# A change to a kernel

A Trainium2 kernel in Tile for eight cores. Each change is traced through the code before it is run; then its result is given, and at the end why.

## The inputs

From the reference program:

~~~python
kernel_name = 'mk_seq_preln_d1_jaxref_r4_00af31'
~~~

The reference program's inputs, by name, type and shape, before any split over the cores:

~~~text
L0_attn_x: bfloat16 [4, 2048, 256]
L0_attn_Wq: bfloat16 [256, 256]
L0_attn_bq: bfloat16 [256]
L0_attn_Wk: bfloat16 [256, 256]
L0_attn_bk: bfloat16 [256]
L0_attn_Wv: bfloat16 [256, 256]
L0_attn_bv: bfloat16 [256]
L0_attn_Wo: bfloat16 [256, 256]
L0_attn_bo: bfloat16 [256]
L0_ffn_W_r: bfloat16 [256, 256]
L0_ffn_W_k: bfloat16 [256, 256]
L0_ffn_W_v: bfloat16 [256, 256]
L0_ffn_mu_r: bfloat16 [256]
L0_ffn_mu_k: bfloat16 [256]
~~~

## The kernel

This version passes the check below.

~~~python
import contextlib
import numpy as np
import concourse.bass as bass
from concourse import mybir
from concourse.masks import make_identity
F32 = mybir.dt.float32
BF16 = mybir.dt.bfloat16
ACT = mybir.ActivationFunctionType
ALU = mybir.AluOpType
AX = mybir.AxisListType
E = 256
H = 16
N = 2048
NQ = 128
NT = 8
NB = 16
HORDER = (0, 2, 4, 6, 1, 3, 5, 7, 8, 10, 12, 14, 9, 11, 13, 15)
STAND_IN = 52.0
def input_shard_spec():
    return {"L0_attn_x": (("core_a", "core_b"), None, None)}
def kernel(tc, ins, outs):
    nc = tc.nc
    x = ins["L0_attn_x"]
    out = outs[0]
    pid = nc.sync.partition_id()
    half = nc.sync.snap(pid % 2)
    own = nc.sync.snap((pid % 2) * 1024)
    pe_half = nc.tensor.snap((nc.tensor.partition_id() % 2) * 128)
    halo = nc.sync.snap(2047 - (pid % 2) * 1024)
    with contextlib.ExitStack() as st:
        cst = st.enter_context(tc.tile_pool(name="cst", bufs=1))
        wk = st.enter_context(tc.tile_pool(name="wk", bufs=2))
        pools = {}
        def psum(name, bufs=1):
            cm = tc.psum_pool(name=name, bufs=bufs, reuse_waits="tile")
            pools[name] = (cm, cm.__enter__())
        def psum_close(name):
            pools.pop(name)[0].__exit__(None, None, None)
        def pt(name, dt, shape=None, tag=None):
            shape = shape or [128, 512 if dt == F32 else 1024]
            return pools[name][1].tile(shape, dt, name=tag or name, tag=tag or name)
        nc.scalar.preload_act_table(ACT.Exp)
        x_sb = cst.tile([128, NB, E], BF16, name="x_sb")
        xq = cst.tile([128, NT, E], BF16, name="xq")
        wnat = {}
        for w in ("L0_attn_Wk", "L0_attn_Wq", "L0_attn_Wv", "L0_attn_Wo", "L0_ffn_W_r", "L0_ffn_W_k", "L0_ffn_W_v"):
            wnat[w] = cst.tile([128, 2, E], BF16, name="n_" + w)
        def load_w(eng, w):
            eng.dma_start(out=wnat[w][:], in_=ins[w][:, :].rearrange("(o p) f -> p o f", p=128))
        xv = x[0, :, :].rearrange("(h b p) f -> p b h f", h=2, p=128)
        def load_x(b0):
            nc.sync.dma_start(out=x_sb[:, b0:b0 + 2, :], in_=xv[:, b0 // 2, :, :])
        def load_xh(b0, nb, h):
            nc.sync.dma_start(out=x_sb[:, b0:b0 + nb, :].rearrange("p (b h) f -> p b h f", h=2)[:, :, h, :],
                              in_=xv[:, b0 // 2:(b0 + nb) // 2, h, :])
        ident = cst.tile([128, 128], BF16, name="ident")
        make_identity(nc, ident[:])
        zt = cst.tile([128, 512], BF16, name="zt")
        nc.vector.memset(zt[:], 0.0)
        load_x(0)
        load_x(2)
        load_w(nc.scalar, "L0_attn_Wk")
        load_w(nc.scalar, "L0_attn_Wq")
        cols = cst.tile([128, 3, 2], BF16, name="cols")
        def load_col(k, vn):
            nc.gpsimd.dma_start(out=cols[:, k, :], in_=ins[vn][:].rearrange("(c p) -> p c", p=128),
                                allow_slow_non_contiguous=True)
        mhalf = cst.tile([128, 4], F32, name="mhalf")
        nc.gpsimd.memset(mhalf[:], -0.5)
        v_aug = cst.tile([128, NB, H, 17], BF16, name="v_aug")
        nc.gpsimd.memset(v_aug[:, :, :, 16:17], 1.0)
        load_col(0, "L0_attn_bq")
        chan = np.arange(128)
        par = (chan // 16) % 2
        hm = np.zeros((128, 8), np.float32)
        hm[chan, chan // 16] = 1.0
        ptab = nc.inline_tensor(np.concatenate([np.stack([1 - par, par], 1), hm], 1).astype(np.float32),
                                name="ptab")
        pm = cst.tile([128, 10], F32, name="pm")
        hmask = pm[:, 2:10]
        load_x(4)
        load_x(6)
        nc.sync.dma_start(out=pm[:], in_=ptab[:, :])
        load_w(nc.scalar, "L0_attn_Wv")
        bv_bc = cst.tile([128, E], BF16, name="bv_bc")
        bo_bc = cst.tile([128, E], BF16, name="bo_bc")
        nc.sync.dma_start(out=bv_bc[:], in_=ins["L0_attn_bv"][:].partition_broadcast(128))
        load_xh(8, 8, 0)
        load_xh(8, 8, 1)
        nc.sync.dma_start(out=xq[:], in_=x[0, bass.ds(own, 1024), :].rearrange("(b p) f -> p b f", p=128))
        hx = cst.tile([1, E], BF16, name="hx")
        nc.sync.dma_start(out=hx[:], in_=x[0, bass.ds(halo, 1), :])
        for w in ("L0_attn_Wo", "L0_ffn_W_r", "L0_ffn_W_k", "L0_ffn_W_v"):
            load_w(nc.sync, w)
        nc.sync.dma_start(out=bo_bc[:], in_=ins["L0_attn_bo"][:].partition_broadcast(128))
        table = nc.inline_tensor(np.array([[0.0], [1.0]], np.float32), name="half_table")
        halff = cst.tile([1, 1], F32, name="halff")
        nc.sync.dma_start(out=halff[:], in_=table[bass.ds(half, 1), :])
        wq = cst.tile([128, 2, 2, 2, 128], BF16, name="wq")
        nc.vector.memset(wq[:], 0.0)
        ones = cst.tile([128, 1], BF16, name="ones")
        rec_all = cst.tile([128, NT, H], F32, name="rec_all")
        rec_h = cst.tile([H, 1], F32, name="rec_h")
        yT = cst.tile([128, 2, NT * NQ + 1], BF16, name="yT")
        NP = 8
        pbuf = [cst.tile([128, 3 * 512], BF16, name=f"pbuf{i}") for i in range(NP)]
        bias_q = cst.tile([128, 2, 2], F32, name="bias_q")
        mu = cst.tile([128, 2, 2], F32, name="mu")
        mu1 = cst.tile([128, 2, 2], F32, name="mu1")
        xb = cst.tile([128, NT, E], F32, name="xb")
        wkT = cst.tile([128, 2, E], BF16, name="wkT")
        wvT = cst.tile([128, 2, E], BF16, name="wvT")
        woT = cst.tile([128, 2, E], BF16, name="woT")
        wrA = cst.tile([128, 2, E], BF16, name="wrA")
        wrB = cst.tile([128, 2, E], BF16, name="wrB")
        wkA = cst.tile([128, 2, E], BF16, name="wkA")
        wkB = cst.tile([128, 2, E], BF16, name="wkB")
        wv2 = cst.tile([128, 2, E], BF16, name="wv2")
        def wt_psum(w, bank):
            for ih in range(2):
                for oh in range(2):
                    nc.tensor.transpose(bank[:, ih * 256 + oh * 128: ih * 256 + oh * 128 + 128],
                                        wnat[w][:, oh, ih * 128:(ih + 1) * 128], ident[:])
            return bank[:, 0:512].rearrange("p (i o) -> p i o", i=2)
        def mbank(dt):
            return pt("m", dt)
        def warm(dst, k):
            for _ in range(k):
                nc.tensor.matmul(dst, lhsT=zt[:, 0:128], rhs=zt[:, 0:dst.shape[-1]], start=True, stop=True)
        def bn(src, npart=128, cnt=[0]):
            cnt[0] += 1
            bs = wk.tile([128, 6], F32, name="bs", tag="bs", bufs=8)
            nc.vector.bn_stats(out=bs[:npart], in_=src)
            return bs
        def rstd(var, n, npart, rs):
            ve = wk.tile([128, 4], F32, name="ve", tag="ve", bufs=4)
            nc.vector.tensor_scalar(out=ve[:npart, :n], in0=var, scalar1=1e-5, scalar2=None, op0=ALU.add)
            nc.gpsimd.tensor_tensor(out=rs, in0=ve[:npart, :n], in1=mhalf[:npart, :n], op=ALU.pow)
        def ln_apply(dst, src, mean, rs):
            nc.vector.tensor_scalar(out=dst, in0=src, scalar1=mean, scalar2=rs, op0=ALU.subtract, op1=ALU.mult)
        kT = cst.tile([128, 2, N], BF16, name="kT")
        qT = cst.tile([128, 2, 2, NT * NQ], BF16, name="qT")
        xnT = cst.tile([128, 2, N], BF16, name="xnT")
        xn_all = cst.tile([128, NB, E], BF16, name="xn_all")
        mv_all = cst.tile([128, NB, 2], F32, name="mv_all")
        rs_all = cst.tile([128, NB], F32, name="rs_all")
        nmr = cst.tile([128, NB], F32, name="nmr")
        bst = {}
        def stats(b):
            bst[b] = bn(x_sb[:, b, :])
        def aggr(b):
            nc.vector.bn_aggr(out=mv_all[:, b, :], in_=bst[b][:])
        def blk_rstd(b0, n):
            rstd(mv_all[:, b0:b0 + n, 1], n, 128, rs_all[:, b0:b0 + n])
        def v_apply(b):
            ln_apply(xn_all[:, b, :], x_sb[:, b, :], mv_all[:, b, 0:1], rs_all[:, b:b + 1])
        def blk_nmr(b0, n):
            sl = slice(b0, b0 + n)
            nc.vector.scalar_tensor_tensor(out=nmr[:, sl], in0=mv_all[:, sl, 0], scalar=-1.0, in1=rs_all[:, sl],
                                           op0=ALU.mult, op1=ALU.mult)
        def p_apply(b):
            nc.gpsimd.tensor_scalar(out=xn_all[:, b, :], in0=x_sb[:, b, :], scalar1=rs_all[:, b:b + 1],
                                    scalar2=nmr[:, b:b + 1], op0=ALU.mult, op1=ALU.add)
        def blk_tr(b0, n, bank, eng="dve"):
            for b in range(n):
                for i in range(2):
                    nc.tensor.transpose(bank[:, i * n * 128 + b * 128: i * n * 128 + b * 128 + 128],
                                        xn_all[:, b0 + b, i * 128:(i + 1) * 128], ident[:])
            dst = xnT[:, :, b0 * 128:(b0 + n) * 128]
            src = bank[:, 0:2 * n * 128].rearrange("p (i c) -> p i c", i=2)
            if eng == "act":
                nc.scalar.copy(dst, src)
            else:
                nc.vector.tensor_copy(dst, src)
        def half_k(G, b0, n, bank, eng="dve"):
            nc_ = n * 128
            for i in range(2):
                nc.tensor.matmul(bank[:, 0:nc_], lhsT=wkT[:, i, G * 128:(G + 1) * 128],
                                 rhs=xnT[:, i, b0 * 128:b0 * 128 + nc_], start=(i == 0), stop=(i == 1))
            dst = kT[:, G, b0 * 128:b0 * 128 + nc_]
            if eng == "act":
                nc.scalar.copy(dst, bank[:, 0:nc_])
            elif eng == "both":
                nc.scalar.copy(dst[:, 0:nc_ // 2], bank[:, 0:nc_ // 2])
                nc.vector.tensor_copy(dst[:, nc_ // 2:], bank[:, nc_ // 2:nc_])
            else:
                nc.vector.tensor_copy(dst, bank[:, 0:nc_])
        def quad_k(qd, G, bank):
            half_k(G, 4 * qd, 4, bank)
        def pair_v(kb, bank):
            for u in range(2):
                for i in range(2):
                    nc.tensor.matmul(bank[:, u * 256:(u + 1) * 256],
                                     lhsT=xnT[:, i, (kb + u) * 128:(kb + u + 1) * 128],
                                     rhs=wvT[:, i, :], start=(i == 0), stop=(i == 1))
            nc.vector.tensor_tensor(
                out=v_aug[:, kb:kb + 2, :, 0:16],
                in0=bank[:, 0:512].rearrange("p (u h d) -> p u h d", u=2, h=H),
                in1=bv_bc[:, :].rearrange("p (h d) -> p h d", h=H).unsqueeze(1).to_broadcast([128, 2, H, 16]),
                op=ALU.add)
        def q_mm(t, e, G, dst):
            for i in range(2):
                nc.tensor.matmul(dst, lhsT=wq[:, i, e, G, :], rhs=xnT[:, i, bass.ds(pe_half + 2 * t * NQ, NQ)],
                                 start=(i == 0), stop=(i == 1))
        def q_proj(t, e, bq):
            for G in range(2):
                q_mm(t, e, G, bq[:, G * NQ:(G + 1) * NQ])
            nc.vector.tensor_tensor(
                out=qT[:, e, :, t * NQ:(t + 1) * NQ], in0=bq[:, 0:2 * NQ].rearrange("p (g c) -> p g c", g=2),
                in1=bias_q[:, e, :].unsqueeze(2).to_broadcast([128, 2, NQ]), op=ALU.add)
        units = [(t, kq, h) for t in range(NT) for kq in range(4) for h in HORDER]
        chunks = [units[i:i + 3] for i in range(0, len(units), 3)]
        NC = len(chunks)
        acc = {}
        stile = {}
        def emit_s(n):
            ch = chunks[n]
            s = stile[n] = pt("s", F32, [128, 3, 512])
            for i in range(4):
                for u, (t, kq, h) in enumerate(ch):
                    G, j, e = h // 8, (h % 8) // 2, h % 2
                    kb = 4 * kq + i
                    nc.tensor.matmul(s[:, u, i * NQ:(i + 1) * NQ],
                                     lhsT=kT[32 * j:32 * j + 32, G, kb * 128:(kb + 1) * 128],
                                     rhs=qT[32 * j:32 * j + 32, e, G, t * NQ:(t + 1) * NQ],
                                     start=True, stop=True)
        def emit_exp(n):
            p_ = pbuf[n % NP]
            nu = len(chunks[n])
            nc.scalar.activation(out=p_[:, 0:nu * 512], in_=stile[n][:, 0:nu, :].rearrange("p u c -> p (u c)"),
                                 func=ACT.Exp, bias=-STAND_IN)
        def emit_pv(n):
            p_ = pbuf[n % NP]
            done = []
            for u, (t, kq, h) in enumerate(chunks[n]):
                first = kq == 0 and h == HORDER[0]
                last = kq == 3 and h == HORDER[-1]
                if first:
                    acc[t] = pt("a", F32)
                for i in range(4):
                    o = (u * 4 + i) * NQ
                    nc.tensor.matmul(acc[t][:, h * 17:(h + 1) * 17], lhsT=p_[:, o:o + 128],
                                     rhs=v_aug[:, 4 * kq + i, h, :], start=first and i == 0, stop=last and i == 3,
                                     skip_group_check=True)
                if last:
                    normalise(t)
                    done.append(t)
            return done
        hs_ = {}
        def warm_acc(k):
            a = acc[max(acc)]
            for _ in range(2 * k):
                nc.tensor.matmul(a[:, 272:512], lhsT=zt[:, 0:128], rhs=zt[:, 0:240], start=False, stop=False,
                                 skip_group_check=True)
        def normalise(t):
            a3 = acc[t][:, 0:H * 17].rearrange("p (h c) -> p h c", h=H)
            nc.vector.reciprocal(rec_all[:, t, :], a3[:, :, 16])
            hs = hs_[t] = wk.tile([128, E], BF16, name="hs", tag="hs")
            nc.vector.tensor_tensor(out=hs[:].rearrange("p (h d) -> p h d", h=H), in0=a3[:, :, 0:16],
                                    in1=rec_all[:, t, :].unsqueeze(2).to_broadcast([128, H, 16]), op=ALU.mult)
        def post(t):
            T = {}
            c0 = t * NQ + 1
            tail = t == NT - 1
            def bank(dt, tag):
                return pt("tl", dt, tag=tag) if tail else mbank(dt)
            def s1():
                bt = bank(BF16, "u0")
                hT = T["hT"] = wk.tile([128, 2, NQ], BF16, name="hT", tag="hT")
                for i in range(2):
                    nc.tensor.transpose(bt[:, i * 128:i * 128 + NQ], hs_[t][:, i * 128:(i + 1) * 128], ident[:])
                nc.vector.tensor_copy(hT[:], bt[:, 0:256].rearrange("p (i c) -> p i c", i=2))
            def s2():
                bo, hT = bank(F32, "u1"), T["hT"]
                for i in range(2):
                    nc.tensor.matmul(bo[:, 0:256], lhsT=hT[:, i, :], rhs=woT[:, i, :], start=(i == 0), stop=(i == 1))
                x1 = T["x1"] = wk.tile([128, E], F32, name="x1", tag="x1", bufs=3)
                nc.vector.tensor_tensor(out=x1[:], in0=bo[:, 0:256], in1=xb[:, t, :], op=ALU.add)
                bs = bn(x1[:])
                mv = T["mv"] = wk.tile([128, 2], F32, name="mv2", tag="mv2")
                rs = T["rs"] = wk.tile([128, 1], F32, name="rs2", tag="rs2")
                nc.vector.bn_aggr(out=mv[:], in_=bs[:])
                rstd(mv[:, 1:2], 1, 128, rs[:])
            def s3():
                y = T["y"] = wk.tile([128, E], BF16, name="y", tag="y")
                for i in range(2 if tail else 1):
                    sl = slice(128 * i, 128 * i + 128) if tail else slice(0, E)
                    ln_apply(y[:, sl], T["x1"][:, sl], T["mv"][:, 0:1], T["rs"][:, 0:1])
            def s4():
                y = T["y"]
                if tail:
                    for i in range(2):
                        bt = pt("tl", BF16, tag=("u2", "u3")[i])
                        nc.tensor.transpose(bt[:, 0:NQ], y[:, i * 128:(i + 1) * 128], ident[:])
                        (nc.vector.tensor_copy, nc.scalar.copy)[i](yT[:, i, c0:c0 + NQ], bt[:, 0:NQ])
                    return
                bt = mbank(BF16)
                for i in range(2):
                    nc.tensor.transpose(bt[:, i * 128:i * 128 + NQ], y[:, i * 128:(i + 1) * 128], ident[:])
                nc.vector.tensor_copy(yT[:, :, c0:c0 + NQ], bt[:, 0:256].rearrange("p (i c) -> p i c", i=2))
            def s5(o):
                bk = bank(F32, ("u4", "u5")[o])
                for q, (wA, sh) in enumerate(((wkB, 0), (wkA, 1))):
                    for i in range(2):
                        nc.tensor.matmul(bk[:, 0:NQ], lhsT=wA[:, i, o * 128:(o + 1) * 128],
                                         rhs=yT[:, i, c0 - 1 + sh:c0 - 1 + sh + NQ],
                                         start=(q == 0 and i == 0), stop=(q == 1 and i == 1))
                if o == 0:
                    T["ka"] = wk.tile([128, 2, NQ], BF16, name="ka", tag="ka")
                u_ = wk.tile([128, NQ], F32, name="u_", tag="u_")
                if tail and o == 1:
                    nc.scalar.activation(out=u_[:], in_=bk[:, 0:NQ], func=ACT.Relu)
                else:
                    nc.vector.tensor_scalar(out=u_[:], in0=bk[:, 0:NQ], scalar1=0.0, scalar2=None, op0=ALU.max)
                nc.vector.tensor_tensor(out=T["ka"][:, o, :], in0=u_[:], in1=u_[:], op=ALU.mult)
            def s6(q):
                if q == 0:
                    T["br"] = bank(F32, "u0")
                wA, sh = ((wrB, 0), (wrA, 1))[q]
                for i in range(2):
                    nc.tensor.matmul(T["br"][:, 0:256], lhsT=yT[:, i, c0 - 1 + sh:c0 - 1 + sh + NQ], rhs=wA[:, i, :],
                                     start=(q == 0 and i == 0), stop=(q == 1 and i == 1))
            def s7():
                th = T["th"] = wk.tile([128, E], F32, name="th", tag="th")
                nc.scalar.activation(out=th[:], in_=T["br"][:, 0:256], func=ACT.Tanh, scale=0.5)
            def s8():
                bv, ka = bank(F32, "u1"), T["ka"]
                for o in range(2):
                    nc.tensor.matmul(bv[:, 0:256], lhsT=ka[:, o, :], rhs=wv2[:, o, :], start=(o == 0), stop=(o == 1))
                mm = wk.tile([128, E], F32, name="mm", tag="mm")
                nc.vector.scalar_tensor_tensor(out=mm[:], in0=T["th"][:], scalar=1.0, in1=bv[:, 0:256],
                                               op0=ALU.add, op1=ALU.mult)
                ob = T["ob"] = cst.tile([128, E], BF16, name=f"ob{t}")
                nc.vector.tensor_tensor(out=ob[:], in0=mm[:], in1=T["x1"][:], op=ALU.add)
            def s9():
                ob = T["ob"]
                ev = cst.tile([128, 8, E], BF16, name=f"ev{t}")
                with tc.collective(replica_groups=[list(range(8))], shared_outs=[ev[:]], sems=1) as cc:
                    (recv,) = cc.sems
                    inc = cc.remote_dma_broadcast_einops(ev[:], ob[:], remote_sem=recv, repeat="R p f -> S p R f")
                    cc.wait_inc(recv, inc, acquire=[ev[:]])
                ov = out[:, :, :].rearrange("b n f -> (b n) f").rearrange("(r n) f -> n r f", r=8)
                nc.sync.dma_start(out=ov[t * NQ:(t + 1) * NQ], in_=ev[:])
            d = 7 if t == 0 else 0
            return [(1, s1), (2, s2), (4, s3), (5, s4), (8 + d, lambda: s5(0)), (9 + d, lambda: s5(1)), (10 + d, lambda: s6(0)),
                    (11 + d, lambda: s6(1)), (12 + d, s7), (13 + d, s8), (14 + d, s9)]
        X = {}
        def h_q():
            b = mbank(F32)
            for G in range(2):
                for e in range(2):
                    for i in range(2):
                        nc.tensor.matmul(b[:, G:G + 1], lhsT=wq[:, i, e, G, :], rhs=xnT[:, i, N - 1:N],
                                         start=(e == 0 and i == 0), stop=(e == 1 and i == 1))
            qh = wk.tile([128, 2], F32, name="qh", tag="qh", bufs=1)
            nc.vector.scalar_tensor_tensor(out=qh[:], in0=cols[:, 0, :], scalar=4.0, in1=b[:, 0:2], op0=ALU.mult, op1=ALU.add)
            X["qd"] = wk.tile([128, 2, 8], BF16, name="qd", tag="qd", bufs=1)
            for G in range(2):
                nc.vector.tensor_scalar(out=X["qd"][:, G, :], in0=hmask, scalar1=qh[:, G:G + 1],
                                        scalar2=None, op0=ALU.mult)
        def h_s(part):
            if part == 0:
                X["s"] = mbank(F32)
            b = X["s"]
            for kb in range(8 * part, 8 * part + 8):
                for G in range(2):
                    nc.tensor.matmul(b[:, kb * 16 + G * 8:kb * 16 + G * 8 + 8], lhsT=kT[:, G, kb * 128:(kb + 1) * 128],
                                     rhs=X["qd"][:, G, :], start=True, stop=True)
        def h_exp():
            X["p"] = wk.tile([128, NB, H], BF16, name="ph", tag="ph", bufs=1)
            nc.scalar.activation(out=X["p"][:].rearrange("p k h -> p (k h)"), in_=X["s"][:, 0:256], func=ACT.Exp,
                                 bias=-STAND_IN)
        def h_pv(part):
            if part == 0:
                X["o"] = mbank(F32)
            b = X["o"]
            for kb in range(4 * part, 4 * part + 4):
                nc.tensor.matmul(b[0:H, 0:272], lhsT=X["p"][:, kb, :], rhs=v_aug[:, kb, :, :].rearrange("p h c -> p (h c)"),
                                 start=(kb == 0), stop=(kb == NB - 1))
            if part < 3:
                return
            o3 = b[0:H, 0:272].rearrange("p (h c) -> p h c", h=H)
            dg = wk.tile([H, H], F32, name="dg", tag="dg", bufs=1)
            nc.vector.tensor_tensor(out=dg[:], in0=o3[:, :, 16], in1=ident[0:H, 0:H], op=ALU.mult)
            nc.vector.tensor_reduce(out=rec_h[:], in_=dg[:], axis=AX.X, op=ALU.add)
            nc.vector.reciprocal(rec_h[:], rec_h[:])
            X["h"] = wk.tile([H, H, 16], BF16, name="hh", tag="hh", bufs=1)
            nc.vector.scalar_tensor_tensor(out=X["h"][:], in0=o3[:, :, 0:16], scalar=rec_h[:, 0:1],
                                           in1=ident[0:H, 0:H].unsqueeze(2).to_broadcast([H, H, 16]), op0=ALU.mult, op1=ALU.mult)
        def h_c():
            b = mbank(F32)
            for i in range(2):
                nc.tensor.matmul(b[:, i:i + 1], lhsT=X["h"][:, 8 * i:8 * i + 8, :].rearrange("p h d -> p (h d)"),
                                 rhs=ones[0:H, 0:1], start=True, stop=True)
            X["hc"] = wk.tile([128, 2], BF16, name="hc", tag="hc", bufs=1)
            nc.vector.tensor_copy(X["hc"][:], b[:, 0:2])
        def h_o():
            b = mbank(F32)
            for i in range(2):
                nc.tensor.matmul(b[0:1, 0:256], lhsT=X["hc"][:, i:i + 1], rhs=woT[:, i, :], start=(i == 0), stop=(i == 1))
            x1 = X["x1"] = wk.tile([1, E], F32, name="x1h", tag="x1h", bufs=1)
            nc.vector.tensor_tensor(out=x1[:], in0=b[0:1, 0:256], in1=bo_bc[0:1, :], op=ALU.add)
            nc.vector.tensor_tensor(out=x1[:], in0=x1[:], in1=hx[:], op=ALU.add)
            bs = bn(x1[:], 1)
            mv = X["mv"] = wk.tile([1, 2], F32, name="mvh", tag="mvh", bufs=1)
            rs = X["rs"] = wk.tile([1, 1], F32, name="rsh", tag="rsh", bufs=1)
            nc.vector.bn_aggr(out=mv[:], in_=bs[0:1])
            rstd(mv[:, 1:2], 1, 1, rs[:])
        def h_y():
            y = X["y"] = wk.tile([1, E], BF16, name="yh", tag="yh", bufs=1)
            ln_apply(y[:], X["x1"][:], X["mv"][:, 0:1], X["rs"][:, 0:1])
            X["m"] = wk.tile([1, 1], BF16, name="hf", tag="hf", bufs=1)
            nc.vector.tensor_copy(X["m"][:], halff[:])
        def h_t():
            b = mbank(F32)
            for i in range(2):
                nc.tensor.matmul(b[:, i:i + 1], lhsT=X["y"][:, i * 128:(i + 1) * 128], rhs=X["m"][:], start=True, stop=True)
            nc.vector.tensor_copy(yT[:, :, 0:1], b[:, 0:2].unsqueeze(2))
        ET = mybir.EngineType
        late = {}
        early = {}
        def later(n, f):
            late.setdefault(n, []).append(f)
        def w_late(k):
            a = wt_psum(("L0_attn_Wo", "L0_ffn_W_r", "L0_ffn_W_k", "L0_ffn_W_v")[k], mbank(BF16))
            if k == 0:
                nc.vector.tensor_copy(woT[:], a)
            elif k == 3:
                nc.vector.tensor_scalar(out=wv2[:], in0=a, scalar1=0.5, scalar2=None, op0=ALU.mult)
            else:
                A, B = ((wrA, wrB), (wkA, wkB))[k - 1]
                for i in range(2):
                    nc.vector.tensor_scalar(out=A[:, i, :], in0=a[:, i, :], scalar1=mu[:, k - 1, i:i + 1], scalar2=None, op0=ALU.mult)
                    nc.vector.tensor_scalar(out=B[:, i, :], in0=a[:, i, :], scalar1=mu1[:, k - 1, i:i + 1], scalar2=None, op0=ALU.mult)
        with tc.manual_schedule(engines={ET.PE, ET.Activation, ET.DVE, ET.Pool}):
            psum("pro")
            pro = {k: pt("pro", dt, tag=k) for k, dt in (("bq", F32), ("wm", F32), ("wk", BF16), ("wq", BF16), ("ra", BF16),
                                                         ("rb", BF16), ("ka", F32), ("wv", BF16))}
            wmt = pro["wm"]
            nc.tensor.matmul(wmt[:, 0:128], lhsT=zt[:, 0:128], rhs=zt[:, bass.ds(pe_half, 128)], start=True, stop=True)
            warm(wmt[:], 5)
            for b0 in (0, 2):
                stats(b0)
                stats(b0 + 1)
                aggr(b0)
                aggr(b0 + 1)
                blk_rstd(b0, 2)
            a = wt_psum("L0_attn_Wk", pro["wk"])
            nc.scalar.copy(wkT[:], a)
            a = wt_psum("L0_attn_Wq", pro["wq"])
            for e in range(2):
                nc.scalar.mul(wq[:, :, e, :, :].rearrange("p i G (j e d) -> p i (G j) e d", e=2, d=16)[:, :, :, e, :],
                              a.rearrange("p i (m e d) -> p i m e d", e=2, d=16)[:, :, :, e, :], 4.0)
            v_apply(0)
            v_apply(1)
            v_apply(2)
            v_apply(3)
            warm(wmt[:], 2)
            blk_tr(0, 2, pro["ra"], "act")
            for e in range(2):
                nc.vector.tensor_scalar(out=bias_q[:, e, :], in0=cols[:, 0, :], scalar1=pm[:, e:e + 1], scalar2=4.0,
                                        op0=ALU.mult, op1=ALU.mult)
            stats(4)
            blk_tr(2, 2, pro["rb"], "dve")
            half_k(0, 0, 2, pro["ka"], "act")
            bq = pro["bq"]
            q_mm(0, 0, 0, bq[:, 0:NQ])
            q_mm(0, 1, 0, bq[:, 2 * NQ:3 * NQ])
            nc.vector.tensor_scalar(out=qT[:, 0, 0, 0:NQ], in0=bq[:, 0:NQ], scalar1=bias_q[:, 0, 0:1], scalar2=None, op0=ALU.add)
            half_k(0, 2, 2, pt("pro", F32, tag="wm"), "both")
            a = wt_psum("L0_attn_Wv", pro["wv"])
            nc.scalar.copy(wvT[:], a)
            nc.vector.tensor_scalar(out=qT[:, 1, 0, 0:NQ], in0=bq[:, 2 * NQ:3 * NQ], scalar1=bias_q[:, 1, 0:1], scalar2=None,
                                    op0=ALU.add)
            psum_close("pro")
            psum("a")
            psum("m")
            psum("s", 2)
            emit_s(0)
            stats(5)
            stats(6)
            stats(7)
            for b in range(4, 8):
                aggr(b)
            blk_rstd(4, 4)
            def abank():
                return pt("a", F32)
            def first():
                bq2 = abank()
                q_mm(0, 0, 1, bq2[:, 0:NQ])
                q_mm(0, 1, 1, bq2[:, NQ:2 * NQ])
                nc.vector.tensor_tensor(out=qT[:, :, 1, 0:NQ], in0=bq2[:, 0:2 * NQ].rearrange("p (e c) -> p e c", e=2),
                                        in1=bias_q[:, :, 1:2].to_broadcast([128, 2, NQ]), op=ALU.add)
                quad_k(0, 1, mbank(F32))
            def st_pair(b):
                for k in range(2):
                    stats(b + k)
                for k in range(2):
                    aggr(b + k)
            def prep(qd, nv=0):
                b0 = 4 * qd
                blk_nmr(b0, 4)
                for b in range(b0, b0 + 4 - nv):
                    p_apply(b)
                for b in range(b0 + 4 - nv, b0 + 4):
                    v_apply(b)
            def misc_consts():
                nc.gpsimd.memset(ones[:], 1.0)
                nc.vector.tensor_copy(mu[:], cols[:, 1:3, :])
                nc.vector.tensor_scalar(out=mu1[:], in0=mu[:], scalar1=-1.0, scalar2=1.0, op0=ALU.mult, op1=ALU.add)
            def xb_add(t):
                nc.gpsimd.tensor_tensor(out=xb[:, t, :], in0=xq[:, t, :], in1=bo_bc[:], op=ALU.add)
            def tr4(qd):
                bank = mbank(BF16)
                blk_tr(4 * qd, 4, bank)
            later(0, first)
            later(2, lambda: prep(1, 2))
            later(2, lambda: st_pair(8))
            later(3, lambda: tr4(1))
            later(3, lambda: st_pair(10))
            later(3, lambda: blk_rstd(8, 4))
            early[4] = lambda: quad_k(1, 0, mbank(F32))
            later(4, lambda: pair_v(0, abank()))
            later(5, lambda: prep(2))
            later(5, lambda: pair_v(2, mbank(F32)))
            later(5, lambda: pair_v(4, abank()))
            later(6, lambda: quad_k(1, 1, mbank(F32)))
            later(6, lambda: st_pair(12))
            later(7, lambda: tr4(2))
            later(8, lambda: quad_k(2, 0, mbank(F32)))
            later(8, lambda: st_pair(14))
            later(8, lambda: blk_rstd(12, 4))
            later(9, lambda: pair_v(6, mbank(F32)))
            later(10, lambda: pair_v(8, mbank(F32)))
            later(10, lambda: prep(3))
            later(11, lambda: quad_k(2, 1, mbank(F32)))
            later(12, lambda: tr4(3))
            later(13, lambda: quad_k(3, 0, mbank(F32)))
            later(14, lambda: pair_v(10, mbank(F32)))
            later(15, lambda: pair_v(12, mbank(F32)))
            later(16, lambda: quad_k(3, 1, mbank(F32)))
            later(17, lambda: pair_v(14, mbank(F32)))
            later(11, lambda: load_col(1, "L0_ffn_mu_r"))
            later(11, lambda: load_col(2, "L0_ffn_mu_k"))
            later(14, misc_consts)
            for t in range(NT):
                later(15 + t, lambda t=t: xb_add(t))
            for t in range(1, NT):
                b0 = {1: 1, 2: 19}.get(t, (64 * (t - 1)) // 3)
                for e in range(2):
                    later(b0 + 17 + e, lambda t=t, e=e: q_proj(t, e, mbank(F32)))
            for k, n in enumerate((24, 27, 28, 35)):
                later(n, lambda k=k: w_late(k))
            for n, f in ((20, h_q), (21, lambda: h_s(0)), (22, lambda: h_s(1)), (23, h_exp), (30, lambda: h_pv(0)),
                         (31, lambda: h_pv(1)), (32, lambda: h_pv(2)), (33, lambda: h_pv(3)), (34, h_c), (35, h_o),
                         (37, h_y), (38, h_t)):
                later(n, f)
            pv = 0
            fill = {n: 2 if n < 3 else 1 for n in range(18)}
            for n in range(NC + 1):
                if n < NC:
                    emit_exp(n)
                if n in early:
                    early[n]()
                if n + 1 < NC:
                    emit_s(n + 1)
                lag = 6 if n < 18 else max(1, 6 - (n - 18) // 2)
                while pv <= n - lag:
                    for t in emit_pv(pv):
                        for k, f in post(t):
                            later(n + k, f)
                    pv += 1
                for f in late.pop(n, []):
                    f()
                if n in fill:
                    if pv == 0:
                        warm(abank()[:], fill[n])
                    else:
                        warm_acc(fill[n])
                if n == NC - 1:
                    psum_close("s")
                    psum("tl")
            for n in sorted(late):
                for f in late[n]:
                    f()
            for name in ("tl", "m", "a"):
                psum_close(name)
~~~

## The check

Each version is built for the chip and then run in the instruction-level simulator with its race detector on. The run must end, and the outputs must be finite and agree with the reference within bounds. A version can fail by a data race, a semaphore race, a deadlock, NaN or inf, wrong values, a read of memory that it has not written, or a refusal by the build. The simulator fills memory that was never written with NaN and refuses most reads of bytes that still belong to an earlier tile. Tile gives a tile its slot at its first write; tiles of one tag take their slots in the order in which the code first writes them, while other ready work may be reordered; a deadlock over slots is found when the kernel is built.

## Change 1, to the kernel above

~~~diff
--- before.py
+++ after.py
@@ -102,7 +102,7 @@
         rec_all = cst.tile([128, NT, H], F32, name="rec_all")
         rec_h = cst.tile([H, 1], F32, name="rec_h")
         yT = cst.tile([128, 2, NT * NQ + 1], BF16, name="yT")
-        NP = 8
+        NP = 10
         pbuf = [cst.tile([128, 3 * 512], BF16, name=f"pbuf{i}") for i in range(NP)]
         bias_q = cst.tile([128, 2, 2], F32, name="bias_q")
         mu = cst.tile([128, 2, 2], F32, name="mu")
@@ -341,9 +341,9 @@
                     cc.wait_inc(recv, inc, acquire=[ev[:]])
                 ov = out[:, :, :].rearrange("b n f -> (b n) f").rearrange("(r n) f -> n r f", r=8)
                 nc.sync.dma_start(out=ov[t * NQ:(t + 1) * NQ], in_=ev[:])
-            d = 7 if t == 0 else 0
-            return [(1, s1), (2, s2), (4, s3), (5, s4), (8 + d, lambda: s5(0)), (9 + d, lambda: s5(1)), (10 + d, lambda: s6(0)),
-                    (11 + d, lambda: s6(1)), (12 + d, s7), (13 + d, s8), (14 + d, s9)]
+            o = (15, 15, 16, 16, 16, 19, 20) if t == 0 else (8, 9, 10, 11, 12, 13, 14)
+            return [(1, s1), (2, s2), (4, s3), (5, s4), (o[0], lambda: s5(0)), (o[1], lambda: s5(1)), (o[2], lambda: s6(0)),
+                    (o[3], lambda: s6(1)), (o[4], s7), (o[5], s8), (o[6], s9)]
         X = {}
         def h_q():
             b = mbank(F32)
@@ -517,46 +517,46 @@
             later(2, lambda: prep(1, 2))
             later(2, lambda: st_pair(8))
             later(3, lambda: tr4(1))
-            later(3, lambda: st_pair(10))
-            later(3, lambda: blk_rstd(8, 4))
             early[4] = lambda: quad_k(1, 0, mbank(F32))
-            later(4, lambda: pair_v(0, abank()))
-            later(5, lambda: prep(2))
-            later(5, lambda: pair_v(2, mbank(F32)))
-            later(5, lambda: pair_v(4, abank()))
+            later(4, lambda: st_pair(10))
+            later(4, lambda: blk_rstd(8, 4))
+            later(5, lambda: pair_v(0, abank()))
             later(6, lambda: quad_k(1, 1, mbank(F32)))
-            later(6, lambda: st_pair(12))
+            later(6, lambda: prep(2, 2))
             later(7, lambda: tr4(2))
+            later(7, lambda: pair_v(2, abank()))
             later(8, lambda: quad_k(2, 0, mbank(F32)))
-            later(8, lambda: st_pair(14))
-            later(8, lambda: blk_rstd(12, 4))
-            later(9, lambda: pair_v(6, mbank(F32)))
-            later(10, lambda: pair_v(8, mbank(F32)))
-            later(10, lambda: prep(3))
+            later(9, lambda: st_pair(12))
+            later(9, lambda: pair_v(4, mbank(F32)))
+            later(10, lambda: st_pair(14))
+            later(10, lambda: blk_rstd(12, 4))
             later(11, lambda: quad_k(2, 1, mbank(F32)))
-            later(12, lambda: tr4(3))
-            later(13, lambda: quad_k(3, 0, mbank(F32)))
-            later(14, lambda: pair_v(10, mbank(F32)))
-            later(15, lambda: pair_v(12, mbank(F32)))
+            later(12, lambda: prep(3, 2))
+            later(12, lambda: pair_v(6, mbank(F32)))
+            later(13, lambda: tr4(3))
+            later(14, lambda: quad_k(3, 0, mbank(F32)))
+            later(15, lambda: pair_v(8, mbank(F32)))
             later(16, lambda: quad_k(3, 1, mbank(F32)))
-            later(17, lambda: pair_v(14, mbank(F32)))
+            later(17, lambda: pair_v(10, mbank(F32)))
+            later(20, lambda: pair_v(12, mbank(F32)))
+            later(21, lambda: pair_v(14, mbank(F32)))
             later(11, lambda: load_col(1, "L0_ffn_mu_r"))
             later(11, lambda: load_col(2, "L0_ffn_mu_k"))
             later(14, misc_consts)
             for t in range(NT):
                 later(15 + t, lambda t=t: xb_add(t))
             for t in range(1, NT):
-                b0 = {1: 1, 2: 19}.get(t, (64 * (t - 1)) // 3)
-                for e in range(2):
-                    later(b0 + 17 + e, lambda t=t, e=e: q_proj(t, e, mbank(F32)))
-            for k, n in enumerate((24, 27, 28, 35)):
+                b0 = (64 * (t - 1)) // 3
+                for n, e in zip({1: (18, 19), 2: (27, 30)}.get(t, (b0 + 17, b0 + 18)), range(2)):
+                    later(n, lambda t=t, e=e: q_proj(t, e, mbank(F32)))
+            for k, n in enumerate((26, 31, 39, 40)):
                 later(n, lambda k=k: w_late(k))
-            for n, f in ((20, h_q), (21, lambda: h_s(0)), (22, lambda: h_s(1)), (23, h_exp), (30, lambda: h_pv(0)),
-                         (31, lambda: h_pv(1)), (32, lambda: h_pv(2)), (33, lambda: h_pv(3)), (34, h_c), (35, h_o),
-                         (37, h_y), (38, h_t)):
+            for n, f in ((22, h_q), (23, lambda: h_s(0)), (24, lambda: h_s(1)), (25, h_exp), (33, lambda: h_pv(0)),
+                         (34, lambda: h_pv(1)), (35, lambda: h_pv(2)), (36, lambda: h_pv(3)), (37, h_c), (38, h_o),
+                         (40, h_y), (41, h_t)):
                 later(n, f)
             pv = 0
-            fill = {n: 2 if n < 3 else 1 for n in range(18)}
+            fill = {n: 2 if n < 3 else 1 for n in range(46) if n not in (5, 7)}
             for n in range(NC + 1):
                 if n < NC:
                     emit_exp(n)
@@ -564,7 +564,7 @@
                     early[n]()
                 if n + 1 < NC:
                     emit_s(n + 1)
-                lag = 6 if n < 18 else max(1, 6 - (n - 18) // 2)
+                lag = 8 if n < 22 else max(1, 8 - (n - 22) // 2)
                 while pv <= n - lag:
                     for t in emit_pv(pv):
                         for k, f in post(t):
~~~

### Trace

1. The diff, hunk by hunk.
   - `NP = 8` becomes 10: two more `pbuf` tiles of 128 x 1536 BF16, 3072 bytes per partition each.
   - `post`: the offset `d` becomes a tuple `o`, moving s5 to s9 of t=0 to offsets 15, 15, 16, 16, 16, 19, 20. This touches the single `m` bank and `yT`, `ka`, `th`.
   - Prologue list: `st_pair`, `blk_rstd`, `prep`, `tr4`, `quad_k`, `pair_v` move. `prep(2)` and `prep(3)` get `nv=2`, and `pair_v(2)` and `pair_v(4)` swap bank kinds.
   - `q_proj` slots: t=1 stays at 18, 19; t=2 goes to 27, 30; the others are as before. `w_late` goes to 26, 31, 39, 40. The h chain moves to 22..41.
   - `fill` covers n<46 without 5 and 7.
   - `lag` starts at 8 and shrinks from n=22.

2. Is there space? Per partition, the large `cst` items are:
   - `x_sb`, `kT`, `qT`, `xnT`, `xn_all`, `xb` at 8192 each, 49152 together;
   - `ev` 8 x 4096 = 32768; `pbuf` 30720; eight transposed weight tiles 8192; `wnat` 7168; `v_aug` 8704; `xq`, `yT`, `ob` about 12300; smaller tiles about 6 KiB.

   That is roughly 155 KB, and `wk` adds some 15 KB. The Trainium skill's page on SBUF gives about 208 KiB usable, so space is not in question. PSUM is unchanged: `a` 1 bank, `m` 1, `s` 2 x 3, in all 8.

3. Is `pbuf` overwritten before its reader is emitted? `emit_exp(n)` writes `pbuf[n % NP]`, last used by chunk n-10. With lag 8, PV of chunk n-10 is emitted at iteration n-2. At n=10, exp rewrites pbuf0 while PV(0) was emitted at n=8. Later lags only shrink, so chunk n-10 is always consumed first.

4. Is K ready when the scores read it? `emit_s(n + 1)` runs in iteration n after `early` and before `late`. Each kq has 16 units: HORDER's first eight heads are G=0, the other eight G=1.
   - kq=1 G0: unit 16, chunk 5, emitted at n=4; `early[4]` writes it just before, from `tr4(1)` at 3.
   - kq=1 G1: unit 24, chunk 8, emitted at 7; `quad_k(1, 1)` at 6.
   - kq=2 G0: unit 32, chunk 10, emitted at 9; `quad_k(2, 0)` at 8. G1: unit 40, chunk 13, emitted at 12; written at 11.
   - kq=3 G0: unit 48, chunk 16, emitted at 15; written at 14. G1: unit 56, chunk 18, emitted at 17; written at 16.

   Every read follows its writer by at least one iteration, or by the order of `early` before `emit_s`.

5. Does the input side of those projections hold?
   - Quad 2: `st_pair(8)` at 2, `st_pair(10)` then `blk_rstd(8, 4)` at 4, `prep(2, 2)` at 6, `tr4(2)` at 7.
   - Quad 3: `st_pair(12)` at 9, `st_pair(14)` then `blk_rstd(12, 4)` at 10, `prep(3, 2)` at 12, `tr4(3)` at 13.

   With `nv=2`, `range(b0, b0 + 4 - nv)` gives blocks 8, 9 to `p_apply` and 10, 11 to `v_apply`, so all four blocks are written. `v_apply` uses SBUF operands only and already served quad 1, blocks 6 and 7. At most four `bs` tiles wait for `aggr`, against eight slots.

6. Is V ready for PV? PV(0) comes at n=8 and needs blocks 0..3: `pair_v(0)` at 5, `pair_v(2)` at 7. Unit 16 is in chunk 5, PV at 13: `pair_v(4)` at 9, `pair_v(6)` at 12. Unit 32 is in chunk 10, PV at 18: `pair_v(8)` at 15, `pair_v(10)` at 17. For chunk 16 the lag matters: n=22 gives bound 14, 23 gives 15, and 24 gives lag 7 and bound 17. PV(16) is thus at 24, after `pair_v(12)` at 20 and `pair_v(14)` at 21. The `pair_v` inputs `xnT` come from the prologue's `blk_tr` for blocks 0..3 and from `tr4` at 3, 7 and 13 for the rest, all earlier.

7. Does an `abank()` tile come after acc[0] is live? Tag "a" has one slot, so an extra tile written there while acc[0] still has accessors would be circular. acc[0] starts in iteration 8. The `abank()` uses are 0 (`first`), 5, 7 and fills with `pv == 0`, that is n=0..4 and 6. `pair_v(4)` at 9 uses `mbank`. At n=8 the PV loop has set pv to 1 before the fill test, so `warm_acc` is taken and `acc` is not empty. No overlap exists.

8. The longer fill: can `warm_acc` land on a finished accumulator? Chunk 21 holds units 63, 64, 65. The bounds at n=25, 26, 27 are 18, 20, 21, so it is emitted at 27: `normalise(0)`, then acc[1] opens in the same chunk. `max(acc)` is then 1. Chunk 42 (126, 127, 128) is emitted at n=43 and opens acc[2] likewise. The fill therefore always targets the open tile, in columns 272:512. Those bits were cleared by the `first` matmul, and the fill writes only 272:512 with `start=False`, so the head columns 0:272 are untouched. As for a bank conflict with `normalise(1)`: the warm matmuls on acc[1] are issued before its last PV. The skill's TensorE page says matmuls complete in program order, so waiting for that last PV covers them. acc[2] waits for the slot.

9. The single `m` bank is the main suspicion: is a new `mbank` taken while an older tile has accesses left?
   - X["s"] lives 23..25. The neighbours are h_q at 22 and `w_late(0)` at 26, with none between. `q_proj(2)` is at 27 and 30, outside.
   - X["o"] lives 33..36. post(0), registered at 27, takes banks at 28, 29, 32, then 42. `w_late` takes 31, 39, 40. h_c is 37, h_o 38, h_t 41. None falls inside.
   - post(0)'s T["br"]: s6(0), s6(1), s7 are all at 43, appended consecutively, and nothing else was put in `late[43]`. s8 is at 46.
   - post(1), registered at 43: 44, 45, 48, 51, 52, br over 53..55, s8 at 56. `q_proj(3)` is at 59 and 60.

   The intervals are disjoint. Later posts start at the same points as the removed d=0 schedule; for t=2, br is 74..76 and the `q_proj(4)` slots are 81, 82.

10. Do post(0) operands exist? woT at 26 precedes s2 at 29. xb[0] is at 15. wrA/wrB come at 31 for s6 at 43; wkA/wkB at 39 for s5 at 42; wv2 at 40 for s8 at 46. yT column 0 is read by s5 at 42 (`c0 - 1` = 0) and written by h_t at 41, from h_y at 40 and h_o at 38. The margin is one iteration, but in the right order. s4 wrote the rest at 32. `mu` is at 14 after `load_col` at 11.

11. Remaining reads: h_q at 22 follows `tr4(3)`; h_s follows kT at 16; h_pv at 33 follows v_aug at 21 and h_exp at 25. qT for t=1: chunk 21 is emitted at 20, `q_proj` at 18 and 19. For t=2: chunk 42 is emitted at 41, `q_proj` by 30. `x1` has three slots: t=0 is held 29..46, t=1 starts at 45, t=2 at 66. `th` and `ka` of t=0 end at 46, before t=1's at 51 and 55. In `post`, `o` is indexed only in the return; the inner `s5(o)` has its own parameter.

12. Weighing: every moved reader follows its writer, and no one-slot tag is taken twice at once. The riskiest new access is s5(0) at 42 reading yT column 0, closed by `(40, h_y), (41, h_t)`. Next is the `m` bank over 33..36, free because `w_late` sits at 31 and 39. The forecast is a pass, with some doubt left for builder effects the printed lines do not show.

Verdict before the run: it passes the check (chance of passing: 90 in 100).

### Result

The version passed the check.

## Why change 1 passed

A near version deadlocked:

~~~text
concourse.bass_interp.DeadlockException: Deadlock detected!
Tile m_1930 (needed by I-1932, InstMatmult from kernel.py::271) is waiting for a slot of tag 'm' (without tag= or offset=, a tile's tag is its name) of pool 'm' (bufs=1); all of that tag's slots are held by m_1927.
If the tiles on a line above must be live at the same time, raise bufs= for their tag or give some of them another tag.
Core 0, ins I-1933, InstMatmult from kernel.py::271 deadlocked waiting for instruction I-1932, InstMatmult from kernel.py::271 to start in instruction I-1933
[cut]
~~~

From that version to this one:

~~~diff
--- before.py
+++ after.py
@@ -342,7 +342,7 @@
                 ov = out[:, :, :].rearrange("b n f -> (b n) f").rearrange("(r n) f -> n r f", r=8)
                 nc.sync.dma_start(out=ov[t * NQ:(t + 1) * NQ], in_=ev[:])
-            d = 7 if t == 0 else 0
-            return [(1, s1), (2, s2), (4, s3), (5, s4), (8 + d, lambda: s5(0)), (9 + d, lambda: s5(1)), (10 + d, lambda: s6(0)),
-                    (11 + d, lambda: s6(1)), (12 + d, s7), (13 + d, s8), (14 + d, s9)]
+            o = (15, 15, 16, 16, 16, 19, 20) if t == 0 else (8, 9, 10, 11, 12, 13, 14)
+            return [(1, s1), (2, s2), (4, s3), (5, s4), (o[0], lambda: s5(0)), (o[1], lambda: s5(1)), (o[2], lambda: s6(0)),
+                    (o[3], lambda: s6(1)), (o[4], s7), (o[5], s8), (o[6], s9)]
         X = {}
         def h_q():
~~~

Pool `m` has one slot (`psum("m")`, default `bufs=1`), and `T["br"]` must hold it from `s6(0)` through `s6(1)` to the read in `s7`. Any `mbank` tile written in between needs the slot before the code releases it. In this version chunk 21 is emitted at n=27 (lag 6), so the tuple's three 16s put `s6(0)`, `s6(1)` and `s7` together at 43. post(1) is registered at 43 and its `s1` takes its bank at 44, after the release.

The near version kept `d = 7`: `s6(0)` at 27+17=44, `s6(1)` at 45, `s7` at 46. Its `late[44]` holds `s6(0)` of t=0, then `s1` of t=1. The new `m` tile waits for `br`, while the matmuls and the read that would free `br` come later in program order, with the PE order fixed by `tc.manual_schedule`. The message says `m_1930` waits for tag `m`, held by `m_1927`; line 271, counted back from change 1's hunk header `-341,9`, is the transpose in `s1`, so by the order of `late[44]` these are the `s1` bank and `br`. I-1932 and I-1933 fit the two transposes of `s1`.

The deciding rule is first-write slot order with the PE order fixed by `tc.manual_schedule`, plus the message's `bufs=1`. In the earlier passing kernel, `d = 7` was safe because lag 6 dropped sooner: post(0) was registered at 24, so `br` spanned 41 to 43.

The trace in hindsight. The forecast was right. Step 9 decided it: it placed post(0) at 27, found `s6(0)`, `s6(1)`, `s7` "all at 43, appended consecutively", and post(1)'s first bank at 44, which is exactly the gap the near version lost. Step 12 named `yT` column 0 and the 33..36 span as the riskiest accesses, not this one-iteration margin, though step 9 had already closed it. The recounted emission points (chunk 21 at 27, chunk 42 at 43, chunk 63 at 64) and the SBUF sum agree with the code. The pass settles step 12's doubt about builder effects, for the build and simulator; a chip run is not run.

To carry over. When a change to a lag moves the iteration at which a delayed stage list is registered, recompute every span over which a one-slot PSUM tile stays live across iterations, and check that no other tile of that tag is first written inside it, the next list's first stages included.
